# A change to a kernel

A Trainium2 kernel in raw Bass. Each change is traced through the code before it is run; then its result is given, and at the end why.

## The inputs

From the reference program:

~~~python
kernel_name = 'mk_hybrid_d2_jaxref_r8_9925c2'
~~~

The reference program's inputs, by name, type and shape:

~~~text
L0_attn_a_x: float32 [4, 1024, 128]
L0_attn_a_q_w: float32 [128, 128]
L0_attn_a_k_w: float32 [128, 128]
L0_attn_a_v_w: float32 [128, 128]
L0_attn_a_o_w: float32 [128, 128]
L0_attn_b_Wq: float32 [128, 128]
L0_attn_b_Wk: float32 [128, 128]
L0_attn_b_Wv: float32 [128, 128]
L0_attn_b_Wb: float32 [128, 4]
L0_attn_b_conv_q: float32 [128, 4]
L0_attn_b_conv_k: float32 [128, 4]
L0_attn_b_conv_v: float32 [128, 4]
L0_attn_b_fir_long: float32 [4, 32, 64]
L0_attn_b_fir_short: float32 [4, 32, 5]
L0_attn_b_W1: float32 [144, 128]
L0_attn_b_b1: float32 [128]
L0_attn_b_W2: float32 [128, 4]
L0_attn_b_b2: float32 [4]
L0_attn_b_log_temp: float32 [4]
L0_attn_b_base_bias: float32 [4, 4]
L0_attn_b_conv_residual_logit: float32 [4]
L0_attn_b_rms_w: float32 [32]
L0_attn_b_Wo: float32 [128, 128]
L0_ffn_w_gate: int32 [384, 128]
L0_ffn_w_up: int32 [384, 128]
L0_ffn_w_down: int32 [128, 384]
L1_attn_a_W_in: float32 [776, 128]
L1_attn_a_conv_w: float32 [512, 1, 7]
L1_attn_a_conv_b: float32 [512]
L1_attn_a_dt_bias: float32 [4]
L1_attn_a_A_log: float32 [4]
L1_attn_a_Dp: float32 [4]
L1_attn_a_fc_D_w: float32 [4, 256]
L1_attn_a_norm_w: float32 [256]
L1_attn_a_W_out: float32 [128, 256]
L1_attn_b_Wq: float32 [128, 128]
L1_attn_b_Wk: float32 [128, 128]
L1_attn_b_Wv: float32 [128, 128]
L1_attn_b_Wo: float32 [128, 128]
L1_attn_b_qn_w: float32 [8]
L1_attn_b_kn_w: float32 [8]
L1_ffn_Wq: float32 [128, 128]
L1_ffn_bq: float32 [128]
L1_ffn_Wk: float32 [128, 128]
L1_ffn_bk: float32 [128]
L1_ffn_Wv: float32 [128, 128]
L1_ffn_bv: float32 [128]
L1_ffn_Wo: float32 [128, 128]
L1_ffn_bo: float32 [128]
L1_ffn_router_w: float32 [128, 1]
L1_ffn_router_b: float32 [1]
L1_ffn_W1: float32 [4, 128, 512]
L1_ffn_b1: float32 [4, 512]
L1_ffn_W2: float32 [4, 512, 128]
L1_ffn_b2: float32 [4, 128]
L1_ffn_ln1_g: float32 [128]
L1_ffn_ln1_b: float32 [128]
L1_ffn_ln2_g: float32 [128]
L1_ffn_ln2_b: float32 [128]
~~~

## The kernel

This version passes the check below. Parts that the changes do not touch are left out, as marked.

~~~python
from contextlib import ExitStack
import concourse.bass as bass
from concourse import mybir
F32 = mybir.dt.float32
BF16 = mybir.dt.bfloat16
I32 = mybir.dt.int32
U32 = mybir.dt.uint32
ALU = mybir.AluOpType
ACT = mybir.ActivationFunctionType
AXX = mybir.AxisListType.X
P = 128
B, L, D = 4, 1024, 128
TPB = L // P
# ... lines 14 to 26 left out
def wait(e, sem, value):
    if not (isinstance(value, int) and value <= 0):
        e.wait_ge(sem, value)
def alone(e, core):
    e.sem_inc(core.s_alone, 1)
def batches(e):
    yield 0
    with e.Fori(1, B) as b:
        yield b
# ... lines 36 to 251 left out
class Ring:
    def __init__(self, slots):
        self.slots, self.at, self.n = slots, {}, 0
# ... lines 255 to 257 left out
    def slot(self, key):
        return self.at[key] % self.slots
    def done(self, key):
        return self.at[key] + 1
    def free(self, key):
        return self.at[key] + 1 - self.slots
# ... lines 264 to 306 left out
def pair_attention(core, name, w, o, wo):
# ... lines 308 to 337 left out
    S = lambda n: c.sem(f"{name}_{n}")
# ... lines 339 to 353 left out
    def sides(u):
        for kind, at in PROJ:
            if u == -plan.lead:
                yield kind, 0
            elif u > 0 and u % plan.batch == at and u // plan.batch + 1 < B:
                yield kind, u // plan.batch + 1
        for kind, at in OUT:
            if u >= plan.batch and u % plan.batch == at:
                yield kind, u // plan.batch - 1
# ... lines 363 to 484 left out
    def scalar(e):
# ... lines 486 to 504 left out
        for key in plan.rows:
            kind, n = key
            if kind == "unit":
                unit(n)
                continue
            if key not in E.at:
                continue
# ... lines 512 to 568 left out
        for kind, n in plan.rows:
# ... lines 570 to 617 left out
        for kind, n in plan.rows:
# ... lines 619 to 656 left out
            for i in range(4):
                e.dma_start(md[par, :, :, i], nmp[32 * i:32 * i + 16, par, :, :]).then_inc(s_mw, 16)
            e.wait_ge(s_mw, 64 * (j + 1))
            for r in range(2):
                for pair in range(2):
                    k = 8 * r + 4 * pair
                    e.dma_start(qs[64 * r + KM:64 * r + KE, buf, pair, half * 512:half * 512 + 512].rearrange("r (t q) -> r t q", t=4),
                                md[par, k:k + 4].rearrange("t r i u -> r t (i u)")).then_inc(s_mr[par], 16)
        for kind, n in plan.rows:
            if kind == "unit":
                if n + plan.lead - 1 in plan.ends:
                    max_rows(plan.ends[n + plan.lead - 1])
                if n == -plan.lead:
                    load(0)
                if n in (2 - plan.lead, 10 - plan.lead):
                    load(1 if n == 2 - plan.lead else 2)
                if n > 1 and n % plan.step == 1 and n // plan.step + RQ - 1 < NSTEP:
                    load(n // plan.step + RQ - 1)
            elif kind == "store":
                for i, (dst, order) in enumerate(((qd, PAIR_Q), (kd, PAIR_K))):
                    e.wait_ge(s_ch[i], NSPLIT * (n + 1))
                    for k, p in enumerate(order):
                        e.dma_start(dst[n * NG:(n + 1) * NG, :, k].rearrange("g r m t -> (g r) m t"), parts[i][:, p, :]).then_inc(s_pw[i], 16)
    core.add("tensor", tensor)
    core.add("scalar", scalar)
    core.add("vector", vector)
    core.add("gpsimd", gpsimd)
    core.add("sync", sync)
    core.prev = (s_md, M.done(("y", B - 1)))
CHAIN = ("moe", "rms", "moe")
C_OB, C_X1, C_RW, C_X = 1, 13, 14, 13
D_KEY, D_ST = 24, 34
NWB, NHB = 6, 3
ET = TPB + NE - 1
EW = 2 * NF * P + NF + D
EB1, EB2 = 2 * NF * P, 2 * NF * P + NF
RW_N = 2 * P + TPB + NE * NE + 3 * ET + 1
UNITS_E = ("xT", "q", "k", "v", "q_sums", "k_sums", "oT", "xsT", "h")
UNITS_M = ("y", "w2", "rank")
class Stream(Plan):
    def __init__(self, kinds, lead):
        super().__init__(False, lead, B * len(kinds))
        self.kinds, self.batches = kinds, B * len(kinds)
    def kind(self, n):
        return self.kinds[n // B]
    def count(self, kind, n):
        return sum(self.kind(i) == kind for i in range(n))
    def splits(self, n):
        return 5 if self.kind(n) == "rms" else 4
    def split_base(self, n):
        return sum(self.splits(i) for i in range(n))
    def before(self, n):
        kind = self.kind(n)
        yield 5, ("norm", n)
        yield 7, ("xn", n)
        for k in range(2):
            yield 18 + 2 * k, ("xT", n, k)
            yield 22 + 2 * k, ("q", n, k)
            yield 26 + 2 * k, ("k", n, k)
            yield 30 + 2 * k, ("v", n, k)
        if kind == "rms":
            for k in range(2):
                yield 34 + k, ("q_sums", n, k)
                yield 36 + k, ("k_sums", n, k)
            yield 39, ("rsqrt", n)
        for k in range(2 * self.splits(n)):
            yield 42 + k, ("split", n, k // self.splits(n), k % self.splits(n))
        yield 54, ("store", n)
    def behind(self, n):
        for k in range(2):
            yield 8 + k, ("oT", n, k)
        yield 13, ("y", n)
        if self.kind(n) != "moe":
            return
        yield 6, ("out_bias", n)
        yield 14, ("stats", n, 0)
        yield 15, ("scale", n, 0)
        for k in range(3):
            yield 32 + k, ("key", n, k)
        yield 36, ("rank", n)
# ... lines 737 to 745 stand in the diff
            yield min(97 + 8 * i, 131), ("w2", n, i)
        yield 132, ("ystore", n)
        yield 138, ("gather", n)
        yield 156, ("stats", n, 1)
        yield 157, ("scale", n, 1)
    def lay(self):
        at = {}
        for n in range(self.batches):
            first = (n - 1) * self.batch
            for p, key in sorted(self.before(n), key=lambda a: a[0]):
                at.setdefault(first + p if n else -self.lead, []).append(key)
            for p, key in sorted(self.behind(n), key=lambda a: a[0]):
                at.setdefault((n + 1) * self.batch + p, []).append(key)
        for u in range(-self.lead, max(at) + 1):
            for key in at.get(u, ()):
                self.rows.append(key)
                if key[0] in UNITS_E:
                    self.e.put(key)
                elif key[0] in UNITS_M:
                    self.m.put(key)
            self.rows.append(("unit", u))
            if 0 <= u < self.units:
                self.e.put(("unit", u, 0))
                self.e.put(("unit", u, 1))
            if 0 <= u + self.lead < self.units:
                self.m.put(("unit", u + self.lead))
            if self.out(u) is not None:
                self.m.put(("out", self.out(u)))
def stream(core, name):
    c = core
    prev = core.prev
    plan = Stream(CHAIN, 40)
    plan.lay()
    E, M, NB = plan.e, plan.m, plan.batches
    NS = NG * NB
    KM = TERMS * HD
    KE = KM + 3
    wm = load_weights(core, name, "w_moe")
    wr = load_weights(core, name, "w_rms")
    rows = c.sb(name + "_rows", [P, 7, D], F32)
    rt = c.sb(name + "_route", [P, RW_N], F32)
    for tile, key in ((rows, "moe_rows"), (rt, "moe_route")):
        core.load(name, tile, key)
    loaded = (c.s_w[name], c.n_w[name])
    rb = wm[:, 4 * P + 2:4 * P + 3]
    hundreds = rt[:, 2 * P:2 * P + TPB]
    at = 2 * P + TPB
    below = rt[:, at:at + NE * NE].rearrange("p (x y) -> p x y", x=NE)
    at += NE * NE
    tile_no = rt[:, at:at + 3 * ET].rearrange("p (j x) -> p j x", x=3)
    at += 3 * ET
    own = rt[:, at:at + 1].to_broadcast([P, ET])
    qd = c.dram(name + "_q_terms_dram", [NS, 2, TERMS, 16, L], BF16)
    kd = c.dram(name + "_k_terms_dram", [NS, 2, TERMS, 16, L], BF16)
    xd = c.dram(name + "_slots_dram", [ET * P, D], F32)
    yd = c.dram(name + "_expert_out_dram", [ET * P, D], F32)
    md = c.dram(name + "_max_parts_dram", [2, 16, 3, 4, 32], BF16)
    ctx = ExitStack()
    sb = lambda n, shape, dt=F32: c.sb(f"{name}_{n}", shape, dt, ctx)
    stats, mv = sb("stats", [P, TPB, 6]), sb("mv", [P, TPB, 2])
    rstd = sb("rstd", [P, TPB])
    xn, xT = sb("xn", [P, 2, TPB, D]), sb("xT", [P, L])
    full = [sb(n + "_full", [P, L]) for n in "qk"]
    rest = sb("split_rest", [P, L])
    parts = [sb(n + "_parts", [P, 3, L], BF16) for n in "qk"]
    sq = [sb(n + "_squares", [P, L]) for n in "qk"]
    eps = sb("eps", [P, 1])
    v = sb("v", [P, 2, TPB, NH, 16])
    qs = sb("q_stack", [P, RQ, 2, L], BF16)
    ks = sb("k_stack", [P, RQ, 2, L], BF16)
    pr = sb("probs", [P, RP, 2, 512])
    acc = sb("acc", [P, 2, 512])
    mx = sb("max_pieces", [P, 2, 2, 8, 2])
    nm = sb("negmax", [P, 2, 32])
    nmt = sb("negmax_t", [P, 2, 32])
    nmr = sb("negmax_rest", [P, 32])
    nmp = sb("negmax_parts", [P, 2, 3, 32], BF16)
    rec = sb("recip", [P, 4, GH])
    o = sb("o", [P, 2, TPB, D])
    oT = sb("oT", [P, L])
    x1 = sb("x1", [P, 2, TPB, D])
    wb = sb("expert_weights", [P, NWB, EW])
    xs, xsT = sb("slots", [P, ET, D]), sb("slots_T", [P, ET * P])
# ... lines 829 to 842 left out
    S = lambda n: c.sem(f"{name}_{n}")
# ... lines 844 to 853 left out
    s_sc, s_xl, s_yl, s_yg, s_zx = S("tokens_scattered"), S("slots_loaded"), S("expert_out_stored"), S("tokens_gathered"), S("slots_zeroed")
    s_wl = [S(f"expert_weights_loaded{i}") for i in range(NWB)]
    s_pc, s_dv, s_px, s_dw, s_rw = S("moe_token_steps"), S("moe_vector_steps"), S("moe_token_last_steps"), S("moe_vector_last_steps"), S("weight_rows_ready")
    s_var = [S(f"moe_variances_ready{k}") for k in range(2)]
    NSET = 7
    nth = lambda n: plan.count("moe", n)
    uses = [len(range(i, ET, NWB)) for i in range(NWB)]
    def x1_of(n):
        return x1[:, nth(n) % 2, :, :]
    def weights_in(n, j):
        return 16 * (nth(n) * uses[j % NWB] + j // NWB + 1)
# ... lines 865 to 889 left out
    def tensor(e):
# ... lines 891 to 961 left out
        for key in plan.rows:
# ... lines 963 to 965 left out
            elif kind == "xT":
                e.wait_ge(s_xn, TPB * n + 4 * (key[2] + 1))
                if n:
                    e.wait_ge(s_ef, E.done(("v", n - 1, 1)))
                transposes(key, lambda t: xn[:, n % 2, t, :])
            elif kind in ("q", "k"):
                i, k = "qk".index(kind), key[2]
                e.wait_ge(s_ed, E.done(("xT", n, k)))
                wide(key, weights(n)[:, i * P:(i + 1) * P], xT[:, k * 512:(k + 1) * 512])
            elif kind == "v":
                take_e(key)
                for t in range(4):
                    T = slice((4 * key[2] + t) * P, (4 * key[2] + t + 1) * P)
                    ins = e.matmul(c.ps[:, ebank(key), t * P:(t + 1) * P], xT[:, T], weights(n)[:, 2 * P:3 * P], start=True, stop=True)
                ins.then_inc(s_ef, 1)
            elif kind in ("q_sums", "k_sums"):
                i, k = "qk".index(kind[0]), key[2]
                e.wait_ge(s_sq[i], 2 * plan.count("rms", n) + k + 1)
                wide(key, wr[:, 4 * P:5 * P], sq[i][:, k * 512:(k + 1) * 512])
            elif kind == "oT":
                e.wait_ge(s_md, M.done(("out", 2 * NG * (n + 1) - 1)))
                transposes(key, lambda t: o[:, n % 2, t, :])
            elif kind == "y":
                e.wait_ge(s_ed, E.done(("oT", n, 1)))
                take_m(key)
                for t in range(TPB):
                    ins = e.matmul(c.ps[:, mbank(key) + t // 4, t % 4 * P:(t % 4 + 1) * P], oT[:, t * P:(t + 1) * P], weights(n)[:, 3 * P:4 * P], start=True, stop=True)
                ins.then_inc(s_mf, 1)
            elif kind == "rank":
                e.wait_ge(s_dv, D_ST * nth(n) + D_KEY)
                take_m(key)
                out = c.ps[:, mbank(key), 0:NE * (TPB + 1)].rearrange("p (x t) -> p x t", x=NE)
                e.matmul(out, counts[:, 0, :], mask[:, :, :], start=True, stop=False, skip_group_check=True)
                for t in range(TPB):
                    ins = e.matmul(out[:, :, t + 1:TPB + 1], counts[:, 1, :], mask[:, :, t:t + 1].to_broadcast([P, NE, TPB - t]), start=False, stop=(t == TPB - 1), skip_group_check=True)
                ins.then_inc(s_mf, 1)
            elif kind == "xsT":
                g = key[2]
                if g == 0:
                    e.wait_ge(s_xl, 16 * (nth(n) + 1))
                take_e(key)
                for j in range(4 * g, min(4 * g + 4, ET)):
                    ins = e.transpose(c.ps[:, ebank(key), (j % 4) * P:(j % 4 + 1) * P], xs[:, j, :], c.ident[:, :])
                ins.then_inc(s_ef, 1)
            elif kind == "h":
                j = key[2]
                e.wait_ge(s_ed, E.done(("xsT", n, j // 4)))
                e.wait_ge(s_wl[j % NWB], weights_in(n, j))
                take_e(key)
                for f in range(NF):
                    ins = e.matmul(c.ps[:, ebank(key), f * P:(f + 1) * P], wb[:, j % NWB, f * P:(f + 1) * P], xsT[:, j * P:(j + 1) * P], start=True, stop=True)
                ins.then_inc(s_ef, 1)
            elif kind == "w2":
                tiles = [j for j in (2 * key[2], 2 * key[2] + 1) if j < ET]
                e.wait_ge(s_ed, E.done(("h", n, tiles[-1])))
                take_m(key)
                for j in tiles:
                    for f in range(NF):
                        ins = e.matmul(c.ps[:, mbank(key), (j % 2) * P:(j % 2 + 1) * P], hid[:, j % NHB, f, :], wb[:, j % NWB, NF * P + f * D:NF * P + (f + 1) * D], start=(f == 0), stop=(f == NF - 1))
                ins.then_inc(s_mf, 1)
    def chunks(i):
        return i * plan.half[0] // 2
    def scalar(e):
        e.wait_ge(*prev)
        e.wait_ge(*loaded)
        e.wait_ge(s_set, NSET)
        def unit(u):
            if 0 <= u < plan.units:
                wait(e, s_pv, (u - RP) // 2 + 1)
                for r in range(2):
                    key = ("unit", u, r)
                    e.wait_ge(s_ef, E.done(key))
                    e.activation(pr[:, u % RP, r, :], c.ps[:, ebank(key), :], ACT.Exp, scale=SCALE).then_inc(s_ed, 1)
            i = plan.copied(u)
            if i is not None:
                e.wait_ge(s_pv, chunks(i + 1))
                if i >= 2:
                    e.wait_ge(s_mf, M.done(("out", i - 2)))
                e.activation(acc[:, i % 2, :], c.ps[:, 7, :], ACT.Copy).then_inc(s_acc, 1)
        for key in plan.rows:
# ... lines 1046 to 1051 stand in the diff
                    e.wait_ge(s_ed, E.done(("qk"[i] + "_sums", n, 1)))
                    e.activation(sq[i][:, :], sq[i][:, :], ACT.Exp, scale=-0.5).then_inc(s_rs, 1)
                continue
            if key not in E.at:
                continue
            k, i, rms = key[2], "qk".find(kind[0]), plan.kind(n) == "rms"
            K, src = slice(k * 512, k * 512 + 512), c.ps[:, ebank(key), :]
            e.wait_ge(s_ef, E.done(key))
            if kind == "xT":
                e.activation(xT[:, K], src, ACT.Copy).then_inc(s_ed, 1)
            elif kind in ("q", "k"):
                wait(e, s_ch[i], plan.split_base(n))
                if rms:
                    e.activation(sq[i][:, K], src, ACT.Square).then_inc(s_sq[i], 1)
                    e.activation(full[i][:, K], src, ACT.Copy, scale=wr[:, 5 * P + i:5 * P + i + 1]).then_inc(s_ed, 1)
                else:
                    e.activation(full[i][:, K], src, ACT.Identity, bias=wm[:, 4 * P + i:4 * P + i + 1]).then_inc(s_ed, 1)
            elif kind == "v":
                if n >= 2:
                    e.wait_ge(s_pv, chunks(2 * NG * (n - 1)))
                e.activation(v[:, n % 2, 4 * k:4 * k + 4, :, 0:HD], src.rearrange("p (t h d) -> p t h d", t=4, d=HD), ACT.Copy).then_inc(s_ed, 1)
            elif kind in ("q_sums", "k_sums"):
                e.activation(sq[i][:, K], src, ACT.Ln, scale=1.0 / HD, bias=eps[:, 0:1]).then_inc(s_ed, 1)
            elif kind == "oT":
                if n:
                    e.wait_ge(s_mf, M.done(("y", n - 1)))
                e.activation(oT[:, K], src, ACT.Copy).then_inc(s_ed, 1)
            elif kind == "xsT":
                m = min(4, ET - 4 * k) * P
                e.activation(xsT[:, k * 512:k * 512 + m], src[:, 0:m], ACT.Copy).then_inc(s_ed, 1)
            elif kind == "h":
                if k >= NHB:
                    e.wait_ge(s_mf, M.done(("w2", n, (k - NHB) // 2)))
                for f in range(NF):
                    ins = e.activation(hid[:, k % NHB, f, :], src[:, f * P:(f + 1) * P], ACT.Relu, bias=wb[:, k % NWB, EB1 + f:EB1 + f + 1])
                ins.then_inc(s_ed, 1)
    def vector(e):
        e.wait_ge(*prev)
        e.wait_ge(*loaded)
        e.memset(c.ps[:, 7, :], 0.0).then_inc(s_set, 1)
        e.memset(nm[:, :, :], 0.0).then_inc(s_set, 1)
        e.memset(mask[:, :, :], 0.0).then_inc(s_set, 1)
        e.tensor_copy(counts[:, :, :].rearrange("p a n -> p (a n)"), rt[:, 0:2 * P]).then_inc(s_set, 1)
        e.memset(xs[:, :, :], 0.0).then_inc(s_set, 1)
        e.wait_ge(s_set, NSET)
        e.wait_ge(s_ob, 1)
        e.tensor_tensor(rows[:, OB, :], rows[:, OB, :], c.ps[:, 3, 0:P], ALU.add).then_inc(s_ob, 1)
        ch, cw = Chain(e, s_dv), Chain(e, s_dw)
        def step(ins):
            ch(ins)
            ch.sync()
        def negate(j):
            e.wait_ge(s_md, M.done(("unit", plan.end(j) - 1)))
            wait(e, s_nmt, j - 1)
            e.tensor_reduce(nm[:, j % 2, 0:16].rearrange("p (r k) -> p k r", r=2), mx[:, j % 2, :, :, :].rearrange("p h k r -> p k r h"), AXX, ALU.max, negate=True).then_inc(s_nm, 1)
        def turn(j):
            e.wait_ge(s_nm, j + 1)
            wait(e, s_mch, 4 * (j - 1))
            e.transpose(nmt[:, j % 2, :], nm[:, j % 2, :]).then_inc(s_nmt, 1)
        def unit(u):
            m = u + plan.lead
            if 0 <= m < plan.units:
                s, j, n = plan.of(m)
                qt, kh, pair = plan.maxes[j % 2][n]
                key = ("unit", m)
                e.wait_ge(s_mf, M.done(key))
                if n == 0:
                    wait(e, s_nm, j - 1)
                e.tensor_reduce(mx[:, j % 2, kh, 4 * pair + qt % 4, :], c.ps[:, mbank(key):mbank(key) + 2, :], AXX, ALU.max).then_inc(s_md, 1)
            if m in plan.ends:
                negate(plan.ends[m])
            if m - 1 in plan.ends:
                turn(plan.ends[m - 1])
            i = plan.out(u)
            if i is not None:
                key = ("out", i)
                e.wait_ge(s_mf, M.done(key))
                if i:
                    e.wait_ge(s_md, M.done(("out", i - 1)))
                src = c.ps[:, mbank(key), :].rearrange("p (t j d) -> p t j d", t=4, j=GH)
                e.reciprocal(rec[:, :, :], src[:, :, :, HD]).then_inc(s_rec, 1)
                e.wait_ge(s_rec, i + 1)
                b, g, half = i // 8, i % 8 // 2, i % 2
                dst = o[:, b % 2, 4 * half:4 * half + 4, 32 * g:32 * g + 32].rearrange("p t (j d) -> p t j d", j=GH)
                e.tensor_tensor(dst, src[:, :, :, 0:HD], rec[:, :, :].unsqueeze(3).to_broadcast([P, 4, GH, HD]), ALU.mult).then_inc(s_md, 1)
        def floor(dst, src, k):
            if k == 0:
                step(e.tensor_copy(ki[:, :], src))
                step(e.tensor_copy(kr[:, :], ki[:, :]))
            else:
                step(e.tensor_tensor(kg[:, :], kr[:, :], src, ALU.is_gt))
                step(e.tensor_tensor(dst, kr[:, :], kg[:, :], ALU.subtract))
        for key in plan.rows:
# ... lines 1145 to 1147 left out
            elif kind == "norm":
                if n >= B and plan.kind(n - B) == "moe":
                    e.wait_ge(s_px, C_X * (nth(n - B) + 1))
# ... lines 1151 to 1158 left out
            elif kind == "y":
                e.wait_ge(s_mf, M.done(key))
                out = c.x[:, n % B * TPB:(n % B + 1) * TPB, :]
                if plan.kind(n) == "moe":
                    e.wait_ge(s_pc, C_RW * nth(n) + C_OB)
# ... lines 1164 to 1166 left out
            elif kind == "stats":
                k = key[2]
                x = x1_of(n)
                if k == 0:
                    e.wait_ge(s_md, M.done(("y", n)))
                    ch.at(D_ST * nth(n))
                else:
                    cw.at((TPB + 1) * nth(n))
                    e.wait_ge(s_yg, 16 * TPB * (nth(n) + 1))
                    cw(e.tensor_tensor(x, x, xs[:, 0:TPB, :], ALU.add))
# ... lines 1177 to 1184 left out
            elif kind == "scale":
                k = key[2]
                if on_vector(n, k):
                    chain = Chain(e, s_px if k else s_pc)
                    chain.at(C_X * nth(n) + 2 if k else C_RW * nth(n) + C_OB + 2)
                    chain.sync()
                    normalise(e, n, k, chain)
            elif kind == "key":
                if key[2] == 0:
                    e.wait_ge(s_pc, C_RW * (nth(n) + 1))
# ... lines 1195 to 1208 left out
            elif kind == "rank":
                wait(e, s_yg, 16 * TPB * nth(n))
# ... lines 1211 to 1226 left out
            elif kind == "w2":
# ... lines 1228 to 1230 left out
                if j == 0:
                    wait(e, s_yl, 16 * nth(n))
                e.tensor_tensor(xs[:, j:j + m, :], c.ps[:, mbank(key), 0:m * P].rearrange("p (t d) -> p t d", t=m), wb[:, j % NWB:j % NWB + m, EB2:EB2 + D], ALU.add).then_inc(s_md, 1)
    def gpsimd(e):
# ... lines 1235 to 1274 left out
        def scale(n, k):
            x, chain = x1_of(n), cx if k else cp
            if k:
                cx.at(C_X * nth(n))
# ... lines 1279 to 1281 left out
            e.wait_ge(s_var[k], nth(n) + 1)
            done(e.tensor_scalar(rs2[:, k, :], mv2[:, k, :, 1], 1e-5, None, ALU.add))
            done(e.tensor_tensor(rs2[:, k, :], rs2[:, k, :], c.neghalf[:, :], ALU.pow))
            if not on_vector(n, k):
                normalise(e, n, k, chain)
                assert chain.n == (C_X if k else C_RW)
        e.memset(v[:, :, :, :, HD:HD + 1], 1.0).then_inc(s_set, 1)
        e.memset(eps[:, :], 1.1920929e-07).then_inc(s_set, 1)
        e.wait_ge(s_set, NSET)
        e.wait_ge(s_ob, 2)
        for key in plan.rows:
            kind, n = key[:2]
            if kind == "unit":
                if n + plan.lead - 1 in plan.ends:
                    max_split(plan.ends[n + plan.lead - 1])
            elif kind == "norm":
                e.wait_ge(s_mv, (n + 1) * TPB)
                e.tensor_scalar(rstd[:, :], mv[:, :, 1], 1e-5, None, ALU.add).then_inc(s_eps, 1)
                e.wait_ge(s_eps, n + 1)
                e.tensor_tensor(rstd[:, :], rstd[:, :], c.neghalf[:, :], ALU.pow).then_inc(s_rstd, 1)
            elif kind == "xn":
                e.wait_ge(s_rstd, n + 1)
                for t in range(TPB):
                    e.tensor_scalar(xn[:, n % 2, t, :], c.x[:, n % B * TPB + t, :], mv[:, t, 0:1], rstd[:, t:t + 1], ALU.subtract, ALU.mult).then_inc(s_xn, 1)
            elif kind == "split":
                split_step(n, key[2], key[3])
            elif kind == "out_bias":
                cp.at(C_RW * nth(n))
                step(e.tensor_tensor(x1_of(n), xn[:, n % 2, :, :], tiled(OB), ALU.add))
                assert cp.n == C_OB
            elif kind == "scale":
                scale(n, key[2])
            elif kind == "scatter":
                e.wait_ge(s_dv, D_ST * (nth(n) + 1))
                e.wait_ge(s_zx, 16)
                wait(e, s_xl, 16 * nth(n))
                for t in range(TPB):
                    e.indirect_dma_start(xd[:, :], bass.IndirectOffsetOnAxis(ap=posi[:, t:t + 1], axis=0), x1_of(n)[:, t, :], None).then_inc(s_sc, 16)
            elif kind == "weights":
                j = key[2]
                if j == 0:
                    e.wait_ge(s_rw, nth(n) + 1)
                if j >= NWB:
                    e.wait_ge(s_md, M.done(("w2", n, (j - NWB) // 2)))
                elif nth(n):
                    last = max(i for i in range(n) if plan.kind(i) == "moe")
                    e.wait_ge(s_md, M.done(("w2", last, ET // 2)))
                e.indirect_dma_start(wb[:, j % NWB, :], None, c.ins["moe_experts"], bass.IndirectOffsetOnAxis(ap=rowi[:, j:j + 1], axis=0)).then_inc(s_wl[j % NWB], 16)
            elif kind == "gather":
                e.wait_ge(s_yl, 16 * (nth(n) + 1))
                e.wait_ge(s_ef, E.done(("xsT", n, 2)))
                for t in range(TPB):
                    e.indirect_dma_start(xs[:, t, :], None, yd[:, :], bass.IndirectOffsetOnAxis(ap=posi[:, t:t + 1], axis=0)).then_inc(s_yg, 16)
    def sync(e):
        e.wait_ge(*prev)
        for buf in range(RQ):
            for r in range(2):
                e.dma_start(ks[64 * r + KM:64 * r + KE, buf, :, :], c.ins["ones3"]).then_inc(s_ones, 16)
        e.wait_ge(s_ones, 96)
        def load(s):
            buf, b = s % RQ, s // NG
            if s >= RQ:
                e.wait_ge(s_ef, E.done(("unit", plan.step * (s - RQ + 1) - 1, 1)))
            for i in range(2):
                e.wait_ge(s_pw[i], 96 * (b + 1))
            for r in range(2):
                for dst, src in ((qs, qd), (ks, kd)):
                    e.dma_start(dst[64 * r:64 * r + KM, buf, :, :], src[s, r].rearrange("i (d a) t -> (i d) a t", a=2)).then_inc(s_ld[buf], 16)
        def max_rows(j):
            buf, half, par = j // 2 % RQ, j % 2, j % 2
            e.wait_ge(s_mch, 4 * (j + 1))
            if j >= 2:
                e.wait_ge(s_mr[par], 64 * (j // 2))
            for i in range(4):
                e.dma_start(md[par, :, :, i], nmp[32 * i:32 * i + 16, par, :, :]).then_inc(s_mw, 16)
            e.wait_ge(s_mw, 64 * (j + 1))
            for r in range(2):
                for pair in range(2):
                    k = 8 * r + 4 * pair
                    e.dma_start(qs[64 * r + KM:64 * r + KE, buf, pair, half * 512:half * 512 + 512].rearrange("r (t q) -> r t q", t=4),
                                md[par, k:k + 4].rearrange("t r i u -> r t (i u)")).then_inc(s_mr[par], 16)
        e.wait_ge(s_set, NSET)
# ... lines 1364 to 1375 stand in the diff
            elif kind == "unit":
                if n + plan.lead - 1 in plan.ends:
                    max_rows(plan.ends[n + plan.lead - 1])
                if n == -plan.lead:
                    load(0)
                if n in (2 - plan.lead, 10 - plan.lead):
                    load(1 if n == 2 - plan.lead else 2)
                if n > 1 and n % plan.step == 1 and n // plan.step + RQ - 1 < NS:
                    load(n // plan.step + RQ - 1)
            elif kind == "store":
                for i, (dst, order) in enumerate(((qd, PAIR_Q), (kd, PAIR_K))):
                    e.wait_ge(s_ch[i], plan.split_base(n + 1))
                    for k, p in enumerate(order):
                        e.dma_start(dst[n * NG:(n + 1) * NG, :, k].rearrange("g r m t -> (g r) m t"), parts[i][:, p, :]).then_inc(s_pw[i], 16)
    core.add("tensor", tensor)
    core.add("scalar", scalar)
    core.add("vector", vector)
    core.add("gpsimd", gpsimd)
    core.add("sync", sync)
    if plan.kind(NB - 1) == "moe":
        core.prev = (s_px, C_X * nth(NB))
    else:
        core.prev = (s_md, M.done(("y", NB - 1)))
def load_weights(core, name, key):
    n = core.ins[key].shape[1]
    w = core.sb(name + "_" + key, [P, n], F32)
    core.load(name, w, key)
    return w
def attn_alibi(core, name):
    w = load_weights(core, name, "w_alibi")
    core.mask_q = core.sb("mask_q", [P, 2, P], BF16)
    core.mask_k = core.sb("mask_k", [P, 2, P], BF16)
    core.id64 = core.sb("id64", [P, 64], BF16)
    core.load(name, core.id64, "id64")
    core.load(name, core.mask_q, "mask_q")
    core.load(name, core.mask_k, "mask_k")
    o = core.sb(name + "_o", [P, B, TPB, D], F32)
    pair_attention(core, name, w, o, w[:, 3 * P:4 * P])
def pair_order(np):
    return np.arange(D).reshape(NG, 2, 2, HD).transpose(0, 2, 3, 1).reshape(D)
def layout_attn(f, r, np):
    bf = mybir.dt.np(BF16)
    def parts(a):
        a = a.astype(np.float64)
        out = []
        for _ in range(3):
            p = a.astype(np.float32).astype(bf)
            out.append(p)
            a = a - p.astype(np.float64)
        return out
    turn = pair_order(np)
    aq, ak, av, ao = [f("L0_attn_a_" + n + "_w") for n in "qkvo"]
    r["w_alibi"] = np.concatenate([aq[:, turn], ak[:, turn], av, ao], 1)
    ones = np.kron(np.eye(NH), np.ones((HD, HD))).astype(np.float32)
    col = lambda n: np.tile(f(n), NH)[:, None]
    wq, wk, wv, wo = [f("L1_attn_b_W" + n).T for n in "qkvo"]
    r["w_rms"] = np.concatenate([wq[:, turn], wk[:, turn], wv, wo, ones[turn][:, turn], col("L1_attn_b_qn_w")[turn], col("L1_attn_b_kn_w")[turn]], 1)
    r["ones3"] = np.ones((3, 2, L), bf)
    q = np.arange(P)
    at = (q % 64)[:, None, None] + 64 * np.arange(2)[None, :, None]
    r["mask_q"] = np.where(at > q[None, None, :], NEG, 0.0).astype(bf)
    r["mask_k"] = np.where(q[None, None, :] > at, NEG, 0.0).astype(bf)
    r["id64"] = np.tile(np.eye(64), (2, 1)).astype(bf)
    ratio = 2.0 ** (-8.0 / NH)
    slope = np.array([np.float32(ratio ** (i + 1)) for i in range(NH)], np.float64) / SCALE
    tok = np.arange(L)
    tile, kk = tok // P, tok % P
    hot = (tile[None, :] == np.arange(1, QT)[:, None]).astype(np.float64)
    one = np.ones((3, L))
    bq = np.concatenate([hot, one, -np.tile(tile, (3, 1))], 0).astype(bf)
    r["bias_q"] = np.ascontiguousarray(np.broadcast_to(bq[:, None, :], (ALIBI_ROWS, 2, L)))
    per_tile = slope * P
    exponent = np.floor(np.log2(per_tile))
    coarse = np.floor(per_tile / 2.0 ** (exponent - 4)) * 2.0 ** (exponent - 4)
    fine = per_tile - coarse
    rows = [np.where(tile <= i, coarse[:, None] * (tile - i)[None, :], 0.0).astype(bf) for i in range(1, QT)]
    rows += parts(slope[:, None] * kk[None, :] + fine[:, None] * tile[None, :])
    rows += [np.broadcast_to(p[:, None], (NH, L)) for p in parts(fine)]
    bk = np.stack(rows, 1).reshape(NG, 2, 2, ALIBI_ROWS, L)
    r["bias_k"] = np.ascontiguousarray(bk.transpose(0, 2, 3, 1, 4))
# ... lines 1456 to 1472 left out
def delta(core, name):
# ... lines 1474 to 1515 left out
    S = lambda n: c.sem(f"{name}_{n}")
# ... lines 1517 to 1530 left out
    slots = Ring(2)
# ... lines 1532 to 1540 left out
    for part, j in order:
        for item in {"head": HEAD, "core": CORE, "tail": TAIL}[part]:
            slots.put((item, j))
    def flat(key):
        n = 2 * slots.slot(key)
        return c.ps[:, n:n + 2, :].rearrange("p a n -> p (a n)")
    def lower(key):
        return 2 * slots.slot(key)
# ... lines 1549 to 1554 left out
    def take(e, key):
        k, m = slots.slot(key), slots.at[key] // 2
        wait(e, s_free[k], m)
        return s_full[k]
    def got(e, key):
        k, m = slots.slot(key), slots.at[key] // 2
        e.wait_ge(s_full[k], m + 1)
        return s_free[k]
    def emptied(e, key):
        k, m = slots.slot(key), slots.at[key] // 2
# ... lines 1565 to 1567 left out
    def tensor(e):
# ... lines 1569 to 1678 left out
        def tail(j):
# ... lines 1680 to 1696 left out
            xs = by_batch(xT[:, j % 2, :]).rearrange("p b n c -> p n b c")
# ... lines 1698 to 1702 left out
            for h in range(DH):
                key = (f"h{h}", j)
                full = take(e, key)
                for k in range(2):
                    e.matmul(bank(lower(key) + k), w[:, DW_W1:DW_W1 + P], xs[:, 4 * k:4 * k + 4], start=True, stop=False)
# ... lines 1708 to 1727 left out
    def scalar(e):
# ... lines 1729 to 1769 left out
        def heart(j):
# ... lines 1771 to 1792 left out
            e.sem_inc(s_free[slots.slot(("scan", j))], 1)
# ... lines 1794 to 2025 left out
    def sync(e):
        for j in range(B):
            e.wait_ge(s_vp, j + 1)
            if j:
                k, m = slots.slot(("long", j - 1)), slots.at[("long", j - 1)] // 2
# ... lines 2031 to 2072 left out
def mamba(core, name):
# ... lines 2074 to 2109 left out
    S = lambda n: c.sem(f"{name}_{n}")
# ... lines 2111 to 2830 left out
~~~

## The check

Each version is built for the chip and then run in the instruction-level simulator with its race detector on. The run must end, and the outputs must be finite and agree with the reference within bounds. A version can fail by a data race, a semaphore race, a deadlock, NaN or inf, wrong values, a read of memory that it has not written, or a refusal by the build. The simulator fills memory that was never written with NaN and refuses most reads of bytes that still belong to an earlier tile. The race detector takes semaphore waits and drains, with what follows from them, as order. Queue order serves between TensorE's matmuls and transposes, except in the row-tile case below; on another engine it does not order a compute instruction's write after an earlier compute instruction's read, whatever the distance. It also counts as data races, when nothing orders them, two engines on one PSUM bank and 32-partition quadrant, reads included; two matmuls from different row tiles of one tiling mode into one bank and quadrant; and two Pool instructions in which different Q7 cores both read or both write the same 16 partitions, the cores being counted from each operand's start partition. A wait on an engine's compute instruction covers its earlier compute instructions. Most reads of SBUF or PSUM bytes last written under another tensor's name are refused, padding included.

## Change 1, to the kernel above

~~~diff
--- before.py
+++ after.py
@@ -737,9 +737,9 @@
         yield 53, ("scatter", n)
         for j in range(ET):
             yield (37, 40, 43, 46, 63, 67)[j] if j < NWB else 98 + 8 * ((j - NWB) // 2), ("weights", n, j)
-        yield 74, ("slots", n)
+        yield 68, ("slots", n)
         for g in range(3):
-            yield 84 + g, ("xsT", n, g)
+            yield 80 + g, ("xsT", n, g)
         for j in range(ET):
             yield 88 + 4 * j, ("h", n, j)
         for i in range(ET // 2 + 1):
@@ -1046,6 +1046,12 @@
             kind, n = key[:2]
             if kind == "unit":
                 unit(n)
+                continue
+            if kind == "slots":
+                e.wait_ge(s_sc, 16 * TPB * (nth(n) + 1))
+                e.wait_ge(s_zx, 16)
+                wait(e, s_dw, (TPB + 1) * nth(n))
+                e.dma_start(xs[:, :, :], xd.rearrange("(j p) d -> p j d", p=P)).then_inc(s_xl, 16)
                 continue
             if kind == "rsqrt":
                 for i in range(2):
@@ -1364,12 +1370,7 @@
         e.dma_start(xd.rearrange("(j p) d -> p j d", p=P), xs[:, :, :]).then_inc(s_zx, 16)
         for key in plan.rows:
             kind, n = key[:2]
-            if kind == "slots":
-                e.wait_ge(s_sc, 16 * TPB * (nth(n) + 1))
-                e.wait_ge(s_zx, 16)
-                wait(e, s_dw, (TPB + 1) * nth(n))
-                e.dma_start(xs[:, :, :], xd.rearrange("(j p) d -> p j d", p=P)).then_inc(s_xl, 16)
-            elif kind == "ystore":
+            if kind == "ystore":
                 e.wait_ge(s_md, M.done(("w2", n, ET // 2)))
                 wait(e, s_yg, 16 * TPB * nth(n))
                 e.dma_start(yd.rearrange("(j p) d -> p j d", p=P), xs[:, :, :]).then_inc(s_yl, 16)
~~~

### Trace

1. The diff by hunk.
 - Plan rows: `("slots", n)` goes from 74 to 68, and `("xsT", n, g)` from 84..86 to 80..82. This touches the E ring order.
 - `scalar`: a `continue` after `unit(n)`, then a `slots` branch that waits on `s_sc`, `s_zx`, `s_dw` and starts the DMA from `xd` to `xs`, incrementing `s_xl`.
 - `sync`: the same branch is removed, and `ystore` becomes the leading `if`.

2. Control flow. In `scalar`, a unit still ends in `continue`. The `slots` branch closes with the existing `continue`, ahead of `if key not in E.at` and `key[2]`, which a two-element key lacks. In `sync`, `if kind == "ystore"` is followed by `elif kind == "unit"`, so the chain is whole. `s_sc, s_xl, s_yl, s_yg, s_zx`, `s_dw`, `nth`, `xd` and `xs` all belong to `stream`.

3. Legality of the DMA on ACT. `xs` is `[P, ET, D]` F32 in SBUF and `xd` is `[ET * P, D]` F32 in DRAM: no cast, transpose or accumulate. The Trainium skill's DMA page gives plain copies from SP or ACT to the hardware generator. Each partition takes ET rows of 512 bytes, far from the descriptor limit.

4. Who writes `xd` first? Sync writes zeros from `xs` (`s_zx` +16). The scatter waits `s_zx` 16, then adds 16 to `s_sc` in each of TPB = 8 copies. First MoE batch, nth 0: ACT waits `s_sc` 128 and `s_zx` 16, and skips `s_dw`. nth 1: `s_sc` 256, `s_dw` 9. Last, nth 7: `s_sc` 1024, `s_dw` 63. Only full counts are used.

5. Can the next scatter disturb a wait or overwrite `xd` early? It has `wait(e, s_xl, 16 * nth(n))`, so for nth 1 it needs the first load complete. That load was issued after ACT passed 128, so `s_sc` cannot grow under the wait. Two `s_xl` increments are likewise ordered through `s_xl`, the scatter and `s_sc`.

6. Who still uses `xs` when ACT's DMA writes it? The sync queue formerly held both `ystore` and `slots`, so a dependence on that queue is the suspicion. For nth 1, `s_dw` 9 requires the vector add `x + xs[:, 0:TPB, :]` and eight later steps of the previous MoE batch. That add waits `s_yg`; the gather waits `s_yl` and `E.done(("xsT", n, 2))`. Store reads, gather writes and transposes are therefore all transitively before the new load. For nth 0 the zeroing DMA's read is covered by `s_zx`, and the vector memset precedes that DMA through `s_set`.

7. Who uses `xs` after the load? Tensor at `g == 0` waits `s_xl` 16*(nth+1), before every transpose. Vector's `w2` write to `xs` follows `s_mf`, hence the `h` matmuls, hence `xsT` copies and transposes, hence the load. `ystore` waits `M.done(("w2", n, ET // 2))`, so it needs no place behind `slots` on sync.

8. Does the E ring break? `lay` puts keys in row order, and tensor and scalar walk the same `plan.rows`. `xsT` at 80, 81, 82 comes before the first `h` at 88. `take_e` and `ebank(key)` derive from the ring; tensor fills and scalar counts in that new order. The copy into SBUF `xsT` over the previous MoE's contents waits `s_ef` for the new transpose, which also covers the older `h` matmuls on tensor.

9. Can ACT now block something it waits for? ACT halts at row 68 of base (n+1)*batch until the scatter at row 53. The scatter needs `s_dv` at D_ST*(nth+1), whose vector work sits at rows 14 to 36. Earlier gpsimd rows include splits 42..51, fed by ACT's q and k copies at 22..28, already issued. `weights` rows 37, 40, 43, 46 precede the scatter and wait only on the previous MoE's `w2` and `s_rw`. Rows 63 and 67 come after the scatter.
 Max work at unit rows up to 53 involves tensor, vector, gpsimd and sync; exp there is ACT's for rows below 68. Sync has lost a stall. Nothing printed makes row 53 need an ACT row past 68. The body that raises `s_rw` is left out, but the scatter already needs all D_ST vector steps and the weights row is unmoved.

10. Tensor waits `s_xl` at row 80, after ACT's row 68, so that wait points backwards too. For the last batch the rows go on past the units and `slots` keeps its place.

11. Forecast: the riskiest access is ACT's load into `xs` after the previous MoE's gather and store, now on another queue; `wait(e, s_dw, (TPB + 1) * nth(n))` closes it through `s_yg` and `s_yl`. No cycle was found, so a pass is expected.

Verdict before the run: it passes the check (chance of passing: 88 in 100).

### Result

The version passed the check. It also gave the right result on a Trainium2 chip.

## Why change 1 passed

A near version deadlocked:

~~~text
DeadlockException: Deadlock detected!
simulate(): machine quiescent with 12 timeline(s) still parked — deadlock:
  The program has branches, so an instruction said to be still to come may never run.
  Core 0: PE is stuck at I-43115 (EventSemaphore, just before kernel.py:1008): stream_slots_loaded (Sem195) is 0 and must be >= 16. Nothing found on this core adds to it under that name.
  Core 0: PL is stuck at I-3678 (EventSemaphore, just before kernel.py:237): stream_negmax_transposed (Sem148) is 15 and must be >= 16. DVE I-23176 (StreamTranspose, kernel.py:1115) would add 1, but comes 17 instructions after I-23146, where DVE is stuck; 80 more instructions would add to it.
[cut]
~~~

From that version to this one:

~~~diff
--- before.py
+++ after.py
@@ -1048,4 +1048,10 @@
                 unit(n)
                 continue
+            if kind == "slots":
+                e.wait_ge(s_sc, 16 * TPB * (nth(n) + 1))
+                e.wait_ge(s_zx, 16)
+                wait(e, s_dw, (TPB + 1) * nth(n))
+                e.dma_start(xs[:, :, :], xd.rearrange("(j p) d -> p j d", p=P)).then_inc(s_xl, 16)
+                continue
             if kind == "rsqrt":
                 for i in range(2):
@@ -1060,9 +1066,4 @@
             if kind == "xT":
                 e.activation(xT[:, K], src, ACT.Copy).then_inc(s_ed, 1)
-            elif kind == "slots":
-                e.wait_ge(s_sc, 16 * TPB * (nth(n) + 1))
-                e.wait_ge(s_zx, 16)
-                wait(e, s_dw, (TPB + 1) * nth(n))
-                e.dma_start(xs[:, :, :], xd.rearrange("(j p) d -> p j d", p=P)).then_inc(s_xl, 16)
             elif kind in ("q", "k"):
                 wait(e, s_ch[i], plan.split_base(n))
~~~

The easiest place to break is the spot where the `slots` branch enters `scalar`. `slots` is in neither `UNITS_E` nor `UNITS_M`, so `lay` never puts its key in the E ring. The loop's `if key not in E.at:` with `continue` would drop it silently. The passing version tests `if kind == "slots":` directly after the unit case, before that filter, and ends with its own `continue`, so a two-element key never reaches `key[2]`.

The near version put the same four statements in `elif kind == "slots":` further down, behind the filter. The DMA was never issued. The message fits: PE waits for `stream_slots_loaded`, which is 0 and must reach 16, and "Nothing found on this core adds to it". PE's wait is `e.wait_ge(s_xl, 16 * (nth(n) + 1))` in the `xsT` case, with nth 0. The Pool wait at 15 of 16, behind a stuck DVE, is likely a consequence.

The rule comes from the code. Data order on `xs` does not depend on the issuing queue: the full counts of `s_sc`, `s_zx` and `s_dw` precede the load, and `s_xl` precedes the transposes.

The trace in hindsight. Step 2 decided it: the new branch stands "ahead of `if key not in E.at` and `key[2]`". Recounted: 16 * 8 = 128 for the first scatter, 256 and 9 for nth 1, 1024 and 63 for nth 7 (eight MoE batches); `xsT` at 80 to 82 precedes `h` at 88. Step 6's "eight later steps" rests on left-out lines, though `TPB + 1` = 9 agrees. Step 9 rests partly on left-out vector lines; the pass settles that ACT's stall at row 68 closes no cycle. The simulator and chip results also settle the queue move of step 6.

To carry over. When a branch moves into another engine's loop over shared plan rows, check that its key reaches the branch past every earlier filter and `continue` there. If a ring-membership test drops it, its semaphore increment never exists and the waiter hangs.
